# A change to a kernel

A Trainium2 kernel in raw Bass. Each change is traced through the code before it is run; then its result is given, and at the end why.

## The inputs

From the reference program:

~~~python
kernel_name = 'mk_gnn_ffn_d1_gnn_r8_b64d75'
~~~

The reference program's inputs, by name, type and shape:

~~~text
x: float32 [12500, 256]
src: int32 [200000]
dst: int32 [200000]
L0_gnn_W1: float32 [256, 256]
L0_gnn_b1: float32 [256]
L0_gnn_W2: float32 [256, 256]
L0_gnn_b2: float32 [256]
L0_gnn_eps: float32 []
L0_gnn_gamma: float32 [256]
L0_gnn_beta: float32 [256]
L0_ffn_gamma: float32 [256]
L0_ffn_beta: float32 [256]
L0_ffn_Wr: float32 [256, 8]
L0_ffn_br: float32 [8]
L0_ffn_W1: float32 [8, 256, 512]
L0_ffn_b1: float32 [8, 512]
L0_ffn_W2: float32 [8, 512, 256]
L0_ffn_b2: float32 [8, 256]
~~~

## The kernel

This version passes the check below. Parts that the changes do not touch are left out, as marked.

~~~python
from contextlib import ExitStack
import concourse.bass as bass
from concourse import mybir
F32, F16, I32, U32 = mybir.dt.float32, mybir.dt.float16, mybir.dt.int32, mybir.dt.uint32
ACT, ALU = mybir.ActivationFunctionType, mybir.AluOpType
AX_X = mybir.AxisListType.X
P = 128
D, KD = 256, 2
H, KH, E = 512, 4, 8
WPS = 4
STEPS = 25
WINDOWS = WPS * STEPS
# ... lines 13 to 16 left out
U = 4
G = 8
# ... lines 19 to 24 left out
TCOLS = TB * U + U
EPS = 1e-5
WSCALE = 64.0
CH = 10
CHUNKS = WINDOWS // CH
XB = 4
RW = 272
# ... lines 32 to 47 stand in the diff
    dve.wait_ge(chain, 1)
    dve.sem_inc(chain, -1)
    dve.tensor_scalar(hv, ve, -0.5, None, ALU.mult)
    dve.tensor_scalar(a.bitcast(I32), ve.bitcast(I32), 1, None, ALU.logical_shift_right).then_inc(chain, 1)
    dve.wait_ge(chain, 1)
    dve.sem_inc(chain, -1)
    dve.tensor_scalar(y.bitcast(I32), a.bitcast(I32), -1.0, RSQRT_SEED, ALU.mult, ALU.add).then_inc(chain, 1)
# ... lines 55 to 57 left out
def newton(dve, chain, y, tmp):
    _, hv, a = tmp
    dve.tensor_tensor(a, y, y, ALU.mult).then_inc(chain, 1)
    dve.wait_ge(chain, 1)
    dve.sem_inc(chain, -1)
    dve.tensor_tensor(a, a, hv, ALU.mult).then_inc(chain, 1)
    dve.wait_ge(chain, 1)
    dve.sem_inc(chain, -1)
    dve.scalar_tensor_tensor(out=y, in0=a, scalar=1.5, in1=y, op0=ALU.add, op1=ALU.mult).then_inc(chain, 1)
    dve.wait_ge(chain, 1)
    dve.sem_inc(chain, -1)
def gnn_moe_kernel(nc, x, src_cols, dst_cols, dst_rows, gW1, gb1, gW2, gb2, geps, ggamma, gbeta,
                   fgamma, fbeta, fWr, fbr, fW1, fb1, fW2, fb2, out):
    table = nc.dram_tensor("normed_rows", (ROWS, 2 * D), F16, kind="Internal").ap()
    xs = nc.dram_tensor("routed_rows", (XS_ROWS, RW), F32, kind="Internal").ap()
    with ExitStack() as ctx:
        def sb(name, shape, dt=F32):
            return ctx.enter_context(nc.sbuf_tensor(name, shape, dt))
        def sem(name):
            return ctx.enter_context(nc.semaphore(name))
        psum = ctx.enter_context(nc.psum_tensor("psum", [P, 8, 512], F32))
# ... lines 79 to 84 left out
        rounds = sb("rounds", [1, 8], I32)
# ... lines 86 to 103 left out
        pad_row = sb("pad_row", [P, RW])
        cnt = sb("cnt", [P, E])
        done = sb("done", [1, E])
# ... lines 107 to 110 left out
        pad_in = sem("pad_in")
        with ExitStack() as first:
            def fsb(name, shape, dt=F32):
                return first.enter_context(nc.sbuf_tensor(name, shape, dt))
# ... lines 115 to 135 left out
            cut_f = fsb("cut_f", [1, 3, 32])
# ... lines 137 to 141 left out
            x_free, stats_ready, high_ready, pair_ready = (
                first.enter_context(nc.semaphore(n)) for n in ("x_free", "stats_ready", "high_ready", "pair_ready"))
            h_free, pool_const, pool_chain = (
                first.enter_context(nc.semaphore(n)) for n in ("h_free", "pool_const", "pool_chain"))
            ends_ready, ends_turned, cols_ready, cols_turned = (
                first.enter_context(nc.semaphore(n)) for n in ("ends_ready", "ends_turned", "cols_ready", "cols_turned"))
# ... lines 148 to 154 left out
            def _(sp):
                for u in range(XB):
                    sp.dma_start(xin[u][:], x_chunk[u]).then_inc(x_in[u], 16)
                for dst, source in ((rows_i[:], dst_rows.rearrange("(c p u) e -> p c (u e)", p=P, u=U)),
                                    (dst_i[:], dst_cols)):
                    sp.dma_start(dst, source).then_inc(edges_in, 16)
                for c in range(CHUNKS):
                    if c + XB < CHUNKS:
                        sp.wait_ge(x_free, 1)
                        sp.sem_inc(x_free, -1)
                        sp.dma_start(xin[c % XB][:], x_chunk[c + XB]).then_inc(x_in[c % XB], 16)
                    sp.wait_ge(pair_ready, 1)
                    sp.sem_inc(pair_ready, -1)
                    sp.dma_start(table_chunk[c], pair[c % 2][:]).then_inc(pair_out[c % 2], 16)
# ... lines 169 to 175 stand in the diff
                        turn(XB * j + u, u)
                turn(CHUNKS - 2, 0)
            @block.gpsimd
            def _(pool):
                pool.memset(ident[:], 0.0)
# ... lines 181 to 255 left out
            def _(dve):
# ... lines 257 to 259 left out
                def moments(c0, u):
# ... lines 261 to 327 left out
                dve.tensor_tensor(nt_k[0:WINDOWS, :], ends_k[0:WINDOWS, 0:1], lo_k[0:WINDOWS, :],
                                  ALU.subtract).then_inc(chain, 1)
                settle()
                dve.tensor_scalar(nt_k[0:WINDOWS, :], nt_k[0:WINDOWS, :], 1.0, None, ALU.max).then_inc(chain, 1)
# ... lines 332 to 344 left out
                dve.tensor_tensor(keep[:, W1], hi[:, W1], lo[:, 0:WINDOWS - 1], ALU.is_equal).then_inc(chain, 1)
                settle()
                dve.tensor_tensor(keep, keep, tmp0, ALU.mult).then_inc(chain, 1)
                settle()
                dve.tensor_tensor(new, new, keep, ALU.subtract)
                dve.tensor_scalar(tmp0, hi, float(U), float(-TB * U), ALU.mult, ALU.add).then_inc(chain, 1)
                settle()
                dve.tensor_tensor(tmp0, tmp0, keep, ALU.mult)
                dve.tensor_tensor(hi, hi, keep, ALU.subtract).then_inc(chain, 1)
# ... lines 354 to 359 left out
                dve.tensor_copy(sums[:, 0, 64:64 + WINDOWS], new).then_inc(chain, 1)
                settle()
                for n in range(7):
                    dve.tensor_tensor(sums[:, (n + 1) % 2, 64:64 + WINDOWS], sums[:, n % 2, 64:64 + WINDOWS],
                                      sums[:, n % 2, 64 - (1 << n):64 + WINDOWS - (1 << n)], ALU.add).then_inc(chain, 1)
# ... lines 365 to 367 left out
                dve.tensor_scalar(cut_i[:, 1, 0:STEPS], upto[:, :, 3], float(G - 1), None, ALU.add).then_inc(chain, 1)
# ... lines 369 to 372 left out
                dve.tensor_copy(cut_f[:, 0:2, 0:STEPS], cut_i[:, :, 0:STEPS]).then_inc(chain, 1)
                settle()
                dve.tensor_tensor(cut_f[:, 2, 0:STEPS], cut_f[:, 0, 0:STEPS], cut_f[:, 1, 0:STEPS],
                                  ALU.min).then_inc(chain, 1)
                settle()
                dve.memset(cut_f[:, 2, 0:1], 0.0).then_inc(chain, 1)
                settle()
# ... lines 380 to 387 stand in the diff
                for i in range(SERVES):
                    ins = dve.tensor_scalar(at_f[:, i, 0:STEPS], upto[:, :, 2], float((i + 1) * APART), None, ALU.add)
                ins.then_inc(chain, 1)
                settle()
                dve.tensor_tensor(at_f[:, 0:SERVES, 0:STEPS], at_f[:, 0:SERVES, 0:STEPS],
                                  cap[:, 0:STEPS].unsqueeze(1).broadcast_to([1, SERVES, STEPS]), ALU.min)
                dve.tensor_scalar(cut_f[:, 0, 0:1], cut_f[:, 2, FFN_FROM:FFN_FROM + 1], float(G), None,
                                  ALU.mult).then_inc(chain, 1)
                settle()
                dve.tensor_copy(at_f[:, 0:SERVES, FFN_FROM:FFN_FROM + 1],
                                cut_f[:, 0, 0:1].unsqueeze(1).broadcast_to([1, SERVES, 1])).then_inc(chain, 1)
                settle()
                dve.tensor_tensor(serve_row[:, :, FFN_FROM + 1:STEPS], at_f[:, 0:SERVES, FFN_FROM + 1:STEPS],
                                  at_f[:, 0:SERVES, FFN_FROM:STEPS - 1], ALU.subtract).then_inc(chain, 1)
# ... lines 402 to 435 left out
        rows = sb("rows", [P, WPS, RW])
# ... lines 437 to 454 left out
        flush_row = sb("flush_row", [1, E], I32)
# ... lines 456 to 469 left out
        mA, mB = psum[:, 6, :], psum[:, 7, :]
        landed = [sem(f"landed{g}") for g in range(G)]
        idx_in = [sem(f"idx_in{g}") for g in range(G)]
        batch_ready = sem("batch_ready")
        batch_used = sem("batch_used")
        onehot_free = sem("onehot_free")
        onehot_ready = sem("onehot_ready")
        xw_free = sem("xw_free")
# ... lines 478 to 480 left out
        z_ready = sem("z_ready")
        z_free = sem("z_free")
        mA_free = sem("mA_free")
        mB_free = sem("mB_free")
# ... lines 485 to 488 left out
        scaled = sem("scaled")
# ... lines 490 to 496 left out
        tab_pe, tab_act, tab_free = sem("tab_pe"), sem("tab_act"), sem("tab_free")
        tile_dma = [sem(f"tile_dma{q}") for q in range(NT)]
# ... lines 499 to 512 left out
        applied = sem("applied")
        act_chain = sem("act_chain")
        b2_in = sem("b2_in")
        w_hi = sem("w_hi")
        stage_free = sem("stage_free")
# ... lines 518 to 525 stand in the diff
        x_step = x.rearrange("(a i p) d -> a p i d", i=WPS, p=P)
        out_step = out.rearrange("(a i p) d -> a p i d", i=WPS, p=P)
        rstd_step = rstd0[:].rearrange("p (a i) -> p i a", i=WPS)
        shift_step = shift0[:].rearrange("p (a i) -> p i a", i=WPS)
        stage = [ys[:, 4 * n:4 * n + 4, :].rearrange("p a n -> p (a n)") for n in range(2)]
        block = ctx.enter_context(nc.Block())
        def steps(eng, first_step, body, tail):
            first_step()
            body(1, 0)
            body(2, 1)
            with eng.Fori(0, (STEPS - 5) // 2) as j:
# ... lines 537 to 546 stand in the diff
            return slice(2 * (1 - p), 2 * (1 - p) + 2)
        def turn_slot(m):
            return 1 if m == 0 else 3 * m + 1
        def in_slot(m):
            return 3 * m + 3
# ... lines 552 to 554 left out
        def _(pool):
            n_before, n_adds, step = (pool.alloc_register(n) for n in ("n_before", "n_adds", "step"))
            until = [pool.alloc_register(f"until{i}") for i in range(SERVES)]
            more, last_out = pool.alloc_register("more"), pool.alloc_register("last_out")
            pool.wait_ge(pad_in, 16)
            def gather_batch(g):
                pool.wait_ge(idx_in[g], 16)
                pool.sem_inc(idx_in[g], -16)
                for j in range(U):
                    pool.indirect_dma_start(
                        ring[:, (g * U + j) * 2 * D:(g * U + j + 1) * 2 * D], None, table,
                        bass.IndirectOffsetOnAxis(ap=idx_now[:, g, j:j + 1], axis=0)).then_inc(landed[g], 16)
            def send(n, done=sent):
                i, j = n // 2, n % 2
                pool.indirect_dma_start(xs, bass.IndirectOffsetOnAxis(ap=pos[:, j, i:i + 1], axis=0),
                                        rows[:, i, :], None).then_inc(done, 16)
            def tile_added():
                pool.wait_ge(added, pool.snap(n_adds, min_val=1, max_val=1 << 9) * 16)
                pool.sem_inc(ys_free, 1)
            def add_tile(q):
                pool.wait_ge(ys_ready, 1)
                pool.sem_inc(ys_ready, -1)
                pool.indirect_dma_start(out, bass.IndirectOffsetOnAxis(ap=node[:, q:q + 1], axis=0),
                                        ys[:, q, :], None, compute_op=ALU.add).then_inc(added, 16)
                pool.reg_add(n_adds, n_adds, 1)
# ... lines 580 to 609 left out
            with pool.If(n > 0):
                with pool.Fori(0, n):
                    for g in range(G):
# ... lines 613 to 616 left out
                        for i in range(SERVES):
                            with pool.If(pool.snap(until[i]) <= 0):
                                serve(i)
                                at = pool.snap(step, min_val=FFN_FROM + 1, max_val=STEPS - 1)
# ... lines 621 to 627 left out
                        gather_batch(g)
            with pool.If(pool.snap(last_out) > 0):
                tile_added()
                pool.nop()
            for i in range(SERVES):
                with pool.If(pool.snap(until[i]) <= 0):
                    serve(i)
# ... lines 635 to 646 stand in the diff
        def _(sp):
            n_rounds = sp.value_load(rounds[0:1, 0:1], min_val=1, max_val=1 << 20)
            k, col, left = (sp.alloc_register(n) for n in ("window", "col", "left"))
            sp.reg_mov(k, 0)
            sp.reg_load(col, col_row[0:1, 0:1])
            sp.reg_load(left, new_row[0:1, 0:1])
            def fetch(g):
                with sp.If(sp.snap(left) <= 0):
                    sp.reg_add(k, k, 1)
                    at = sp.snap(k, min_val=0, max_val=WINDOWS + 1)
# ... lines 657 to 659 left out
                at = sp.snap(col, min_val=0, max_val=TCOLS - U)
                with nc.allow_non_contiguous_dma(reason="a few columns of indices"):
                    sp.dma_start(idx_now[:, g, :], src_cols[:, bass.ds(at, U)]).then_inc(idx_in[g], 16)
# ... lines 663 to 666 left out
            sp.sem_inc(batch_used, BEHIND - 1)
            with sp.Fori(0, n_rounds) as n:
                for g in range(G):
                    sp.wait_ge(landed[g], (n + 1) * (16 * U))
                    sp.sem_inc(batch_ready, 1)
                    sp.wait_ge(batch_used, 1)
                    sp.sem_inc(batch_used, -1)
# ... lines 674 to 685 stand in the diff
            left, now = pe.alloc_register("left"), pe.alloc_register("now")
            expert = [pe.alloc_register(f"expert{n}") for n in range(2)]
            RSTEP, OSTEP = U * 2 * D, U * P
            pe.reg_mov(held, (G - 1) * RSTEP)
            pe.reg_mov(spare, 0)
            def sum_batch(bank, start):
                pe.wait_ge(onehot_ready, 1)
                pe.sem_inc(onehot_ready, -1)
                at = pe.snap(spare, min_val=0, max_val=(G - 1) * OSTEP)
                row = pe.snap(held, min_val=0, max_val=(G - 1) * RSTEP)
                for j in range(U):
                    ins = pe.matmul(agg(bank), onehot[:, bass.ds(at + j * P, P)],
                                    ring[:, bass.ds(row + j * 2 * D, 2 * D)], start=start and j == 0, stop=False)
                    if j == 0 and not start:
                        ins.then_inc(batch_used, 1)
# ... lines 701 to 710 left out
            def sum_part(k, bank, most, first, last):
# ... lines 712 to 725 left out
            def sum_edges(k, bank):
                sum_part(k, bank, None, True, True)
            def turn_z(p, bank, free):
                pe.wait_ge(z_ready, 1 if p == 0 else 2)
                pe.sem_inc(z_ready, -(1 if p == 0 else 2))
# ... lines 731 to 741 left out
            def gnn1(p, bank, free):
                pe.wait_ge(zT_ready, 1)
                pe.sem_inc(zT_ready, -1)
                pe.wait_ge(free, 1)
                pe.sem_inc(free, -1)
                for j in range(KD):
                    for k in range(KD):
                        ins = pe.matmul(bank[:, j * D:(j + 1) * D], gW1s[:, k, j * P:(j + 1) * P], zT[:, k, :],
                                        start=(k == 0), stop=(k == KD - 1))
                ins.then_inc(to_act, 1)
            def gnn2(p, bank, free):
                pe.wait_ge(aT_ready, 1)
                pe.sem_inc(aT_ready, -1)
                pe.wait_ge(free, 1)
                pe.sem_inc(free, -1)
                for i in range(2):
                    for k in range(KD):
                        ins = pe.matmul(bank[:, i * D:(i + 1) * D], aT[p][:, k, i * P:(i + 1) * P], gW2s[:, k, :],
                                        start=(k == 0), stop=(k == KD - 1))
                ins.then_inc(to_dve, 1)
            def turn_x(p, bank, free):
# ... lines 763 to 772 left out
            def route():
                pe.wait_ge(xT_for_pe, 2)
                pe.sem_inc(xT_for_pe, -2)
                pe.wait_ge(mA_free, 1)
                pe.sem_inc(mA_free, -1)
                for i in range(WPS):
                    for k in range(KD):
                        ins = pe.matmul(mA[:, i * E:(i + 1) * E], xT32[:, k, i * P:(i + 1) * P], fWrs[:, k, :],
                                        start=(k == 0), stop=(k == KD - 1))
                ins.then_inc(to_dve, 1)
            def rank_rows():
# ... lines 784 to 795 left out
            def turn_tile(m):
                pe.wait_ge(tile_dma[m % NT], 16)
                pe.sem_inc(tile_dma[m % NT], -16)
                for k in range(KD):
                    ins = pe.transpose(xsT[:, k * P:(k + 1) * P], tile_in[:, m % NT, k * P:(k + 1) * P], ident[:])
                ins.then_inc(turned_tile, 1)
            def expert_in(m):
                pe.reg_load(expert[m % 2], tab[0:1, 1, m:m + 1])
                at = pe.snap(pe.snap(expert[m % 2], min_val=0, max_val=E - 1) * (KD * H))
# ... lines 805 to 815 left out
            def expert_out(m):
                e = pe.snap(expert[m % 2], min_val=0, max_val=E - 1)
                at = pe.snap(e * (KH * D))
# ... lines 819 to 830 left out
            def tiles(n):
                for m in range(NT):
                    if n == in_slot(m):
                        expert_in(m)
                    if n == turn_slot(m):
                        turn_tile(m)
                    if n == out_slot(m):
                        expert_out(m)
                if n == out_slot(NT - 1):
                    pe.sem_inc(tab_free, 1)
            def first_step():
                pe.wait_ge(opeps_ready, 1)
                pe.sem_inc(opeps_ready, -1)
                pe.sem_inc(mA_free, 1)
                pe.sem_inc(mB_free, 1)
                sum_edges(0, 0)
                sum_edges(1, 1)
                pe.wait_ge(z_ready, 1)
                pe.sem_inc(z_ready, -1)
# ... lines 850 to 853 left out
                sum_edges(3, 1)
                turn_z(1, mB, mB_free)
                gnn1(1, mB, mB_free)
                gnn2(1, mB, mB_free)
                sum_edges(4, 0)
                sum_edges(5, 1)
# ... lines 860 to 866 stand in the diff
                    if n == 0:
                        pe.wait_ge(z_ready, 1)
                        pe.sem_inc(z_ready, -1)
                        sum_edges(4 * b + 2, 0)
                        if not prepares(b):
                            pe.wait_ge(tab_pe, 1)
                            pe.sem_inc(tab_pe, -1)
# ... lines 874 to 884 left out
                    if n == 6:
                        gnn2(0, mB, mB_free)
                    if n == 8:
                        turn_z(1, mB, mB_free)
                    if n == 9:
                        gnn1(1, mB, mB_free)
# ... lines 891 to 899 stand in the diff
                        turn_x(1, mB, mB_free)
# ... lines 901 to 927 stand in the diff
            at_row = act.alloc_register("at_row")
            expert = [act.alloc_register(f"expert{n}") for n in range(2)]
            w_pieces = [(fW1[e].rearrange("(k p) h -> p k h", p=P), KD) for e in range(E)] + \
                       [(fW2[e].rearrange("(k p) d -> p k d", p=P), KH) for e in range(E)]
            tile_flat = tile_in[:].rearrange("p q d -> p (q d)")
            def load_x(b, s):
                act.dma_start(xw[s][:], x_step[STEPS - 1 - b]).then_inc(x_dma[s], 16)
            def norm_x(b, s, p):
# ... lines 936 to 945 left out
            def copy_zT(bank, free):
                act.wait_ge(to_act, 1)
                act.sem_inc(to_act, -1)
                act.activation(zT[:].rearrange("p k n -> p (k n)"), bank, ACT.Identity).then_inc(act_chain, 1)
                act.wait_ge(act_chain, 1)
                act.sem_inc(act_chain, -1)
                act.sem_inc(free, 1)
                act.sem_inc(zT_ready, 1)
            def relu_a(p, bank, free):
                act.wait_ge(to_act, 1)
                act.sem_inc(to_act, -1)
                for j in range(KD):
                    ins = act.activation(aT[p][:, j, :], bank[:, j * D:(j + 1) * D], ACT.Relu, bias=gb1s[:, j:j + 1])
                ins.then_inc(act_chain, 1)
                act.wait_ge(act_chain, 1)
                act.sem_inc(act_chain, -1)
                act.sem_inc(free, 1)
                act.sem_inc(aT_ready, 1)
            def copy_xT(p, bank, free):
                act.wait_ge(to_act, 1)
                act.sem_inc(to_act, -1)
                cols = slice(2 * p * P, 2 * (p + 1) * P)
                act.activation(xT32[:, :, cols], bank.rearrange("p (k n) -> p k n", k=KD),
                               ACT.Identity).then_inc(act_chain, 1)
                act.wait_ge(act_chain, 1)
                act.sem_inc(act_chain, -1)
                act.sem_inc(free, 1)
                act.sem_inc(xT_for_pe, 1)
            def apply(dst, v, ready):
                act.wait_ge(dev_ready, 1)
                act.sem_inc(dev_ready, -1)
                for i in range(WPS):
                    ins = act.activation(dst[:, i, 0:D], v[:, i, :], ACT.Identity, bias=small[:, 4, i:i + 1],
                                         scale=small[:, 3, i:i + 1])
                ins.then_inc(ready, 1)
            def gate_tanh():
                act.wait_ge(gap_ready, 1)
                act.sem_inc(gap_ready, -1)
                act.activation(tanh[:], gap[:], ACT.Tanh, scale=0.5).then_inc(tanh_ready, 1)
            def rows_are_sent(steps_so_far):
                act.wait_ge(sent, steps_so_far * (16 * 2 * WPS))
            def load_tile(m):
                act.reg_load(at_row, tab[0:1, 0, m:m + 1])
                at = act.snap(at_row, min_val=0, max_val=XS_ROWS - P)
# ... lines 990 to 994 left out
            def gelu(m):
                act.reg_load(expert[m % 2], tab[0:1, 1, m:m + 1])
                at = act.snap(act.snap(expert[m % 2], min_val=0, max_val=E - 1) * KH)
# ... lines 998 to 1006 left out
            def scale_out(m):
# ... lines 1008 to 1019 left out
            def tiles(n):
# ... lines 1021 to 1037 left out
            def store_y(b):
                act.wait_ge(y_done, 1)
                act.sem_inc(y_done, -1)
                act.dma_start(out_step[STEPS - 1 - b], y[:]).then_inc(out_dma, 16)
            def y_is_free():
                act.wait_ge(out_dma, 16)
                act.sem_inc(out_dma, -16)
                act.sem_inc(y_free, 1)
# ... lines 1046 to 1069 left out
            def first_step():
# ... lines 1071 to 1079 left out
                act.sem_inc(ys_free, NT)
# ... lines 1081 to 1086 left out
                norm_x(1, 1, 0)
                y_is_free()
                apply(t, r, applied)
                apply(t, y, applied)
                apply(rows, t, scaled)
                store_y(0)
# ... lines 1093 to 1107 stand in the diff
                    if n == 1:
                        copy_zT(mB, mB_free)
                        gate_tanh()
                    if n == 3:
                        relu_a(0, mB, mB_free)
                    if n == 8:
# ... lines 1114 to 1120 stand in the diff
                    if n == 15:
                        apply(t, r, applied)
                    if n == 22:
                        apply(t, y, applied)
                        store_y(b)
                    if n == 27:
                        rows_are_sent(b)
                        apply(rows, t, scaled)
# ... lines 1129 to 1156 stand in the diff
        def _(dve):
            spare, tile, left, now = (dve.alloc_register(n) for n in ("spare", "tile", "left", "now"))
            dve.reg_mov(spare, 0)
            def settle():
                dve.wait_ge(chain, 1)
                dve.sem_inc(chain, -1)
            def onehot_batch(half):
# ... lines 1164 to 1166 left out
                at = dve.snap(tile, min_val=0, max_val=TCOLS - U)
# ... lines 1168 to 1173 left out
            def open_window(k, half):
                dve.reg_load(tile, held_row[0:1, bass.ds(k, 1)])
                dve.reg_load(left, new_row[0:1, bass.ds(k, 1)])
                dve.tensor_scalar(iota_k[:, half, :], iota16[:], base[:, bass.ds(k, 1)], None, ALU.add).then_inc(chain, 1)
                settle()
                onehot_batch(half)
                dve.reg_load(tile, col_row[0:1, bass.ds(k, 1)])
# ... lines 1181 to 1184 left out
            def onehots_part(half, most, first):
                dve.reg_alu(now, left, 1 << 20 if most is None else most, ALU.min)
                dve.reg_alu(left, left, now, ALU.subtract)
                n = dve.snap(now, min_val=0, max_val=1 << 20)
                if first:
                    onehot_batches(half, n)
                else:
                    with dve.If(n > 0):
                        onehot_batches(half, n)
            def onehots(k, half):
                open_window(k, half)
                onehots_part(half, None, True)
            def add_z(j):
# ... lines 1198 to 1205 left out
                dve.scalar_tensor_tensor(out=z[:, i, :], in0=hw[:, i, :], scalar=opeps[:, 0:1],
                                         in1=agg(j % 2)[:, 0:D], op0=ALU.mult, op1=ALU.add).then_inc(chain, 1)
                settle()
                dve.tensor_tensor(z[:, i, :], z[:, i, :], agg(j % 2)[:, D:2 * D], ALU.add).then_inc(z_ready, 1)
            def residual(p, bank, free):
# ... lines 1211 to 1222 left out
            def moments(v):
                for i in range(WPS):
                    ins = dve.bn_stats(bstats[:, i, :], v[:, i, :])
                ins.then_inc(chain, 1)
                settle()
                for i in range(WPS):
                    ins = dve.bn_aggr(bmv[:, i, :], bstats[:, i, :])
                ins.then_inc(chain, 1)
                settle()
            tmp = [small[:, n, 0:WPS] for n in range(3)]
            def deviations_1():
                rsqrt_seed(dve, chain, rstd, bmv[:, :, 1], tmp)
            def deviations_2():
                newton(dve, chain, rstd, tmp)
                newton(dve, chain, rstd, tmp)
                dve.scalar_tensor_tensor(out=shift, in0=bmv[:, :, 0], scalar=-1.0, in1=rstd,
                                         op0=ALU.mult, op1=ALU.mult).then_inc(dev_ready, 1)
            def over_i(a):
                return a.unsqueeze(1).broadcast_to([P, WPS, D])
            def ln_gamma():
                dve.wait_ge(applied, 1)
                dve.sem_inc(applied, -1)
                dve.tensor_tensor(t[:], t[:], over_i(ggs[:]), ALU.mult).then_inc(chain, 1)
                settle()
            def ln_beta():
                dve.tensor_tensor(t[:], t[:], over_i(gbs[:]), ALU.add).then_inc(chain, 1)
                settle()
            def add_x(s):
                dve.wait_ge(y_free, 1)
                dve.sem_inc(y_free, -1)
                dve.scalar_tensor_tensor(out=y[:], in0=t[:], scalar=0.0, in1=xw[s][:], op0=ALU.max,
                                         op1=ALU.add).then_inc(chain, 1)
                settle()
                dve.sem_inc(xw_free, 1)
                dve.sem_inc(y_done, 1)
            def second_moments():
                dve.wait_ge(applied, 1)
                dve.sem_inc(applied, -1)
                moments(t)
            def affine_rows():
                dve.wait_ge(scaled, 1)
                dve.sem_inc(scaled, -1)
                dve.tensor_tensor(rows[:, :, 0:D], rows[:, :, 0:D], over_i(fgB[:]), ALU.mult).then_inc(chain, 1)
                settle()
                dve.tensor_tensor(rows[:, :, 0:D], rows[:, :, 0:D], over_i(fbB[:]), ALU.add).then_inc(xn_ready, 1)
            def top_two():
# ... lines 1269 to 1285 left out
            def choose():
                for j in range(2):
                    ins = dve.tensor_tensor(mask[:, j], iota_f[:, 0:E].unsqueeze(1).broadcast_to([P, WPS, E]),
                                            top_f[:, :, j:j + 1].broadcast_to([P, WPS, E]), ALU.is_equal)
                ins.then_inc(chain, 1)
                settle()
                dve.tensor_tensor(both[:].rearrange("p (i e) -> p i e", i=WPS), mask[:, 0], mask[:, 1],
                                  ALU.add).then_inc(mask_ready, 1)
            def gates():
# ... lines 1295 to 1308 left out
            def places():
# ... lines 1310 to 1312 left out
                dve.tensor_tensor(rank[:], mA[:, 0:n].rearrange("p (i e) -> p i e", i=WPS),
                                  cnt[:].unsqueeze(1).broadcast_to([P, WPS, E]), ALU.add).then_inc(chain, 1)
# ... lines 1315 to 1317 left out
                dve.tensor_tensor(cnt[:], cnt[:], mA[:, n:n + E], ALU.add).then_inc(chain, 1)
                settle()
                dve.sem_inc(mA_free, 1)
# ... lines 1321 to 1323 left out
            def pick_tiles(nt, whole):
                dve.wait_ge(tab_free, 2)
                dve.sem_inc(tab_free, -2)
                full, upto, before, c0, c1, d = (tf[:, n, :] for n in range(6))
                if whole:
                    dve.tensor_tensor(ti[:], cnt[0:1, :], done[:], ALU.subtract).then_inc(chain, 1)
                else:
                    dve.scalar_tensor_tensor(out=ti[:], in0=cnt[0:1, :], scalar=float(P - 1), in1=done[:],
                                             op0=ALU.add, op1=ALU.subtract).then_inc(chain, 1)
# ... lines 1333 to 1338 left out
                dve.tensor_tensor(sq, full.unsqueeze(1).broadcast_to([1, E, E]), lower8[:], ALU.mult).then_inc(chain, 1)
# ... lines 1340 to 1345 left out
                dve.tensor_tensor(sq, upto.unsqueeze(1).broadcast_to([1, nt, E]),
                                  iota_f[0:1, 0:nt].unsqueeze(2).broadcast_to([1, nt, E]), ALU.is_le).then_inc(chain, 1)
# ... lines 1348 to 1350 left out
                dve.scalar_tensor_tensor(out=spot[:, 0:E], in0=before, scalar=float(-P), in1=done[:], op0=ALU.mult,
                                         op1=ALU.add).then_inc(chain, 1)
                settle()
                sq = tsq[:, 0:nt, :]
                dve.tensor_tensor(d, c1, c0, ALU.subtract)
                dve.tensor_scalar(tab[:, 1, 0:nt], te[:, 0, 0:nt], float(E - 1), None, ALU.min)
# ... lines 1357 to 1363 stand in the diff
                settle()
                dve.scalar_tensor_tensor(out=tab[:, 0, 0:nt], in0=iota_f[0:1, 0:nt], scalar=float(P),
                                         in1=te[:, 1, 0:nt], op0=ALU.mult, op1=ALU.add).then_inc(chain, 1)
                settle()
                dve.sem_inc(tab_pe, 1)
                dve.sem_inc(tab_act, 1)
            def low_tile(m):
                dve.wait_ge(xhi_ready, 1)
                dve.sem_inc(xhi_ready, -1)
                dve.tensor_tensor(xlo[:], xsT, xhi[:], ALU.subtract).then_inc(xlo_ready, 1)
            def rest_of_gelu(m):
                dve.wait_ge(g_ready, 1)
                dve.sem_inc(g_ready, -1)
                dve.tensor_tensor(hid_lo[m % 2][:], g32[m % 2][:], hid_hi[m % 2][:], ALU.subtract).then_inc(lo_ready, 1)
            def tiles(n):
                for m in range(NT):
                    if n == in_slot(m) + 1:
                        rest_of_gelu(m)
                for m in range(NT):
                    if n == turn_slot(m):
                        low_tile(m)
            def weight_lo(n):
# ... lines 1386 to 1389 left out
                dve.scalar_tensor_tensor(out=lo[:, part], in0=stage[n % 2], scalar=WSCALE,
                                         in1=hi[:, part], op0=ALU.mult, op1=ALU.subtract).then_inc(stage_free, 1)
# ... lines 1392 to 1417 left out
            def first_step():
                dve.sem_inc(onehot_free, G)
                dve.sem_inc(z_free, 2)
                dve.sem_inc(tab_free, 2)
                dve.memset(ring[:, (G - 1) * U * 2 * D:G * U * 2 * D], 0.0)
                ids = rows.bitcast(I32)[:, :, AT_ID]
                dve.memset(rows[:], 0.0).then_inc(chain, 1)
# ... lines 1425 to 1452 left out
                deviations_2()
                second_moments()
                deviations_1()
                deviations_2()
                add_z(0)
                add_z(1)
# ... lines 1459 to 1465 stand in the diff
                    else:
                        tiles(n)
                    if n == 1:
                        top_two()
                        choose()
# ... lines 1471 to 1500 left out
                    if n == 23:
                        second_moments()
                    if n == 24:
                        deviations_1()
                    if n == 25:
                        deviations_2()
                    if n == 27:
# ... lines 1508 to 1528 stand in the diff
                        top_two()
                        choose()
                    if n == 2:
# ... lines 1532 to 1543 stand in the diff
    import concourse.bacc as bacc
    from concourse.bass_utils import run_bass_kernel_spmd
    nodes = inputs["x"].shape[0]
    x = np.zeros((ROWS, D), np.float32)
    x[:nodes] = inputs["x"]
# ... lines 1549 to 1569 left out
~~~

## The check

Each version is built for the chip and then run in the instruction-level simulator with its race detector on. The run must end, and the outputs must be finite and agree with the reference within bounds. A version can fail by a data race, a semaphore race, a deadlock, NaN or inf, wrong values, a read of memory that it has not written, or a refusal by the build. The simulator fills memory that was never written with NaN and refuses most reads of bytes that still belong to an earlier tile.

## Change 1, to the kernel above

~~~diff
--- before.py
+++ after.py
@@ -32,16 +32,18 @@
 AT_GATE, AT_ID = D, D + E
 CAP = ROWS + P
 NT = 8
-TAIL = 23
+FLUSH, TAIL = 24, 15
+EARLY = 4
 FFN_FROM = 3
-XS_ROWS = E * CAP + TAIL * P
+XS_ROWS = E * CAP + FLUSH * P
 SLOTS = 32
 NPIECES = 2 * E
 SERVES = 4
 APART = 2
 PARTS = ((12, 2), (15, 2), (18, 2), (21, 3), (24, 4), (28, None))
 RSQRT_SEED = float(0x5F3759DF)
-assert TAIL * P <= 2 * P * (WINDOWS - 4 * (STEPS - FFN_FROM + 1) + 4) + E * (P - 1)
+assert FLUSH * P > 2 * P * WPS * (STEPS - 1) - NT * P * (STEPS - 1 - FFN_FROM + 1) + E * (P - 1) - P
+assert FLUSH % NT == 0 and (TAIL + 1) * P > 2 * P * WPS + E * (P - 1)
 def rsqrt_seed(dve, chain, y, var, tmp):
     ve, hv, a = tmp
     dve.tensor_scalar(ve, var, EPS, None, ALU.add).then_inc(chain, 1)
@@ -169,7 +171,7 @@
                 sp.wait_ge(pad_ready, 1)
                 sp.sem_inc(pad_ready, -1)
                 sp.dma_start(xs[E * CAP:XS_ROWS, :].rearrange("(t p) d -> p t d", p=P),
-                             pad_row[:].unsqueeze(1).broadcast_to([P, TAIL, RW])).then_inc(pad_in, 16)
+                             pad_row[:].unsqueeze(1).broadcast_to([P, FLUSH, RW])).then_inc(pad_in, 16)
             def over_chunks(eng, turn):
                 with eng.Fori(0, CHUNKS // XB) as j:
                     for u in range(0, XB, 2):
@@ -380,8 +382,10 @@
                 dve.tensor_tensor(rounds[:, 1:FFN_FROM + 1], cut_f[:, 2, 1:FFN_FROM + 1], cut_f[:, 2, 0:FFN_FROM],
                                   ALU.subtract)
                 dve.tensor_copy(rounds[:, 0:1], cut_f[:, 1, STEPS - 1:STEPS])
-                dve.tensor_tensor(rounds[:, FFN_FROM + 1:FFN_FROM + 2], cut_f[:, 1, STEPS - 1:STEPS],
+                dve.tensor_tensor(rounds[:, FFN_FROM + 1:FFN_FROM + 2], cut_f[:, 2, STEPS - 1:STEPS],
                                   cut_f[:, 2, FFN_FROM:FFN_FROM + 1], ALU.subtract)
+                dve.tensor_tensor(rounds[:, FFN_FROM + 2:FFN_FROM + 3], cut_f[:, 1, STEPS - 1:STEPS],
+                                  cut_f[:, 2, STEPS - 1:STEPS], ALU.subtract)
                 cap = at_f[:, SERVES, :]
                 dve.tensor_copy(cap[:, 0:STEPS - 1], upto[:, 1:STEPS, 0])
                 dve.tensor_copy(cap[:, STEPS - 1:STEPS], upto[:, STEPS - 1, 3:4])
@@ -518,8 +522,8 @@
         weights_ready = sem("weights_ready")
         pe_chain = sem("pe_chain")
         opeps_ready = sem("opeps_ready")
-        flush_ready = sem("flush_ready")
-        flush_in = sem("flush_in")
+        flush_ready, last_flush_ready = sem("flush_ready"), sem("last_flush_ready")
+        flush_in, last_flush_in = sem("flush_in"), sem("last_flush_in")
         x_dma = [sem(f"x_dma{s}") for s in range(2)]
         out_dma = sem("out_dma")
         w_dma = [sem(f"w_dma{s}") for s in range(2)]
@@ -537,10 +541,7 @@
                 for u in range(2):
                     body(2 * j + 3 + u, u)
             body(STEPS - 2, 0)
-            body(STEPS - 1, 1)
             tail()
-        def is_last(b):
-            return isinstance(b, int) and b == STEPS - 1
         def prepares(b):
             return isinstance(b, int) and b < FFN_FROM
         def halves(p):
@@ -635,12 +636,32 @@
                     if i == SERVES - 1:
                         tile_added()
                     pool.nop()
+            pool.reg_load(n_before, rounds[0:1, FFN_FROM + 2:FFN_FROM + 3])
+            n = pool.snap(n_before, min_val=0, max_val=1 << 20)
+            for r in range(EARLY):
+                with pool.If(n > r):
+                    for g in range(G):
+                        gather_batch(g)
+                        if r + g > 0:
+                            tile_added()
+                        add_tile(g)
+                    pool.nop()
+            with pool.If(n > EARLY):
+                with pool.Fori(EARLY, n):
+                    for g in range(G):
+                        gather_batch(g)
+            for r in range(EARLY):
+                with pool.If(n <= r):
+                    for g in range(G):
+                        if r + g > 0:
+                            tile_added()
+                        add_tile(g)
+                    pool.nop()
+            tile_added()
             wait_places()
             for n in range(2 * WPS):
-                add_tile(n)
                 send(n)
-                tile_added()
-            for m in range(NT + TAIL):
+            for m in range(TAIL):
                 add_tile(m % NT)
                 tile_added()
         @block.sync
@@ -674,12 +695,12 @@
                     fetch((g - BEHIND) % G)
             for g in range(G - BEHIND):
                 sp.wait_ge(idx_in[g], 16)
-            sp.wait_ge(flush_ready, 1)
-            sp.sem_inc(flush_ready, -1)
+            sp.wait_ge(last_flush_ready, 1)
+            sp.sem_inc(last_flush_ready, -1)
             for e in range(E):
                 sp.reg_load(col, flush_row[0:1, e:e + 1])
                 at = sp.snap(col, min_val=0, max_val=E * CAP - P)
-                sp.dma_start(xs[bass.ds(at, P), :], pad_row[:]).then_inc(flush_in, 16)
+                sp.dma_start(xs[bass.ds(at, P), :], pad_row[:]).then_inc(last_flush_in, 16)
         @block.tensor
         def _(pe):
             held, spare = pe.alloc_register("held"), pe.alloc_register("spare")
@@ -860,7 +881,6 @@
                 turn_x(0, mA, mA_free)
                 turn_x(1, mB, mB_free)
             def body(b, s):
-                last = is_last(b)
                 if isinstance(b, int) and b == FFN_FROM - 1:
                     pe.sem_inc(f2_free, 1)
                 for n in range(SLOTS):
@@ -891,9 +911,9 @@
                     if n == 11:
                         gnn2(1, mB, mB_free)
                     for i, (at, most) in enumerate(PARTS):
-                        if n == at and not last:
+                        if n == at:
                             sum_part(4 * b + 4, 0, most, i == 0, most is None)
-                    if n == 30 and not last:
+                    if n == 30:
                         sum_edges(4 * b + 5, 1)
                     if n == 31:
                         turn_x(0, mA, mA_free)
@@ -901,27 +921,55 @@
                 if isinstance(b, int) and b == FFN_FROM - 1:
                     pe.wait_ge(weights_ready, 1)
                     pe.sem_inc(weights_ready, -1)
-            def tail():
-                pe.sem_inc(batch_used, G)
+            def more_tiles(count, beside):
+                pe.wait_ge(tab_pe, 1)
+                pe.sem_inc(tab_pe, -1)
+                turn_tile(0)
+                for m in range(count):
+                    expert_in(m)
+                    beside()
+                    if m + 1 < count:
+                        turn_tile(m + 1)
+                    if m > 0:
+                        expert_out(m - 1)
+                expert_out(count - 1)
+                pe.sem_inc(tab_free, 1)
+            def last_body():
+                k = WINDOWS - 1
                 for n in range(SLOTS):
                     if n == 0:
+                        pe.wait_ge(z_ready, 1)
+                        pe.sem_inc(z_ready, -1)
+                        sum_edges(k - 1, 0)
                         pe.wait_ge(tab_pe, 1)
                         pe.sem_inc(tab_pe, -1)
+                    if n == 3:
+                        gnn1(0, mB, mB_free)
                     tiles(n)
                     if n == 1:
                         route()
+                        turn_z(0, mB, mB_free)
                     if n == 2:
                         rank_rows()
-                pe.wait_ge(tab_pe, 1)
-                pe.sem_inc(tab_pe, -1)
-                turn_tile(0)
-                for m in range(TAIL):
-                    expert_in(m)
-                    if m + 1 < TAIL:
-                        turn_tile(m + 1)
-                    if m > 0:
-                        expert_out(m - 1)
-                expert_out(TAIL - 1)
+                    if n == 4:
+                        sum_part(k, 1, 4, True, False)
+                    if n == 6:
+                        gnn2(0, mB, mB_free)
+                    if n > 4 and n % 3 == 0 and n <= in_slot(NT - 1):
+                        sum_part(k, 1, 1, False, False)
+                more_tiles(FLUSH, lambda: sum_part(k, 1, 1, False, False))
+                sum_part(k, 1, None, False, True)
+                pe.sem_inc(batch_used, G)
+                turn_z(1, mB, mB_free)
+                gnn1(1, mB, mB_free)
+                gnn2(1, mB, mB_free)
+                turn_x(0, mA, mA_free)
+                turn_x(1, mB, mB_free)
+            def tail():
+                last_body()
+                route()
+                rank_rows()
+                more_tiles(TAIL, lambda: None)
             steps(pe, first_step, body, tail)
         @block.scalar
         def _(act):
@@ -1093,15 +1141,13 @@
                 copy_xT(0, mA, mA_free)
                 copy_xT(1, mB, mB_free)
             def body(b, s):
-                last = is_last(b)
                 for n in range(SLOTS):
                     if prepares(b):
                         prepare(b, n)
                     if n == 0:
-                        if not last:
-                            act.wait_ge(xw_free, 1)
-                            act.sem_inc(xw_free, -1)
-                            load_x(b + 1, s)
+                        act.wait_ge(xw_free, 1)
+                        act.sem_inc(xw_free, -1)
+                        load_x(b + 1, s)
                         norm_x(b, 1 - s, 1)
                     if not prepares(b):
                         tiles(n)
@@ -1114,7 +1160,7 @@
                         copy_zT(mB, mB_free)
                     if n == 9:
                         relu_a(1, mB, mB_free)
-                    if n == 13 and not last:
+                    if n == 13:
                         norm_x(b + 1, s, 0)
                     if n == 14:
                         y_is_free()
@@ -1129,28 +1175,60 @@
                     if n == 31:
                         copy_xT(0, mA, mA_free)
                         copy_xT(1, mB, mB_free)
-            def tail():
-                for n in range(SLOTS):
-                    tiles(n)
-                    if n == 1:
-                        gate_tanh()
+            def flush_lists():
+                act.wait_ge(flush_ready, 1)
+                act.sem_inc(flush_ready, -1)
+                for e in range(E):
+                    act.reg_load(at_row, flush_row[0:1, e:e + 1])
+                    at = act.snap(at_row, min_val=0, max_val=E * CAP - P)
+                    act.dma_start(xs[bass.ds(at, P), :], pad_row[:]).then_inc(flush_in, 16)
+            def more_tiles(count):
                 act.wait_ge(tab_act, 1)
                 act.sem_inc(tab_act, -1)
-                rows_are_sent(STEPS)
-                act.wait_ge(flush_in, 16 * E)
-                act.sem_inc(flush_in, -16 * E)
                 for m in range(NT):
                     load_tile(m)
                 high_tile(0)
-                for m in range(TAIL):
+                for m in range(count):
                     gelu(m)
-                    if m + 1 < TAIL:
+                    if m + 1 < count:
                         high_tile(m + 1)
                     if m > 0:
                         scale_out(m - 1)
-                        if m - 1 + NT < TAIL:
+                        if m - 1 + NT < count:
                             load_tile(m - 1 + NT)
-                scale_out(TAIL - 1)
+                scale_out(count - 1)
+                act.sem_inc(tab_free, 1)
+            def last_body():
+                b, s = STEPS - 1, 1
+                for n in range(SLOTS):
+                    if n == 0:
+                        norm_x(b, 1 - s, 1)
+                    tiles(n)
+                    if n == 1:
+                        copy_zT(mB, mB_free)
+                        gate_tanh()
+                    if n == 2:
+                        flush_lists()
+                    if n == 3:
+                        relu_a(0, mB, mB_free)
+                rows_are_sent(b)
+                act.wait_ge(flush_in, 16 * E)
+                more_tiles(FLUSH)
+                copy_zT(mB, mB_free)
+                relu_a(1, mB, mB_free)
+                y_is_free()
+                apply(t, r, applied)
+                apply(t, y, applied)
+                store_y(b)
+                apply(rows, t, scaled)
+                copy_xT(0, mA, mA_free)
+                copy_xT(1, mB, mB_free)
+            def tail():
+                last_body()
+                gate_tanh()
+                rows_are_sent(STEPS)
+                act.wait_ge(last_flush_in, 16 * E)
+                more_tiles(TAIL)
                 act.wait_ge(out_dma, 16)
             steps(act, first_step, body, tail)
         @block.vector
@@ -1357,7 +1435,11 @@
                 dve.tensor_tensor(sq, iota_f[0:1, 0:E + 1].unsqueeze(1).broadcast_to([1, nt, E + 1]),
                                   te[:, 0, 0:nt].unsqueeze(2).broadcast_to([1, nt, E + 1]), ALU.is_equal).then_inc(chain, 1)
                 settle()
-                dve.scalar_tensor_tensor(out=done[:], in0=d, scalar=float(P), in1=done[:], op0=ALU.mult, op1=ALU.add)
+                if whole:
+                    dve.scalar_tensor_tensor(out=done[:], in0=d, scalar=float(P), in1=done[:], op0=ALU.mult,
+                                             op1=ALU.add)
+                else:
+                    dve.tensor_copy(done[:], cnt[0:1, :])
                 dve.tensor_tensor(sq, sq, spot[:].unsqueeze(1).broadcast_to([1, nt, E + 1]), ALU.mult).then_inc(chain, 1)
                 settle()
                 dve.tensor_reduce(te[:, 1, 0:nt], sq, AX_X, ALU.add).then_inc(chain, 1)
@@ -1459,7 +1541,6 @@
                 affine_rows()
                 onehots(6, 0)
             def body(b, s):
-                last = is_last(b)
                 for n in range(SLOTS):
                     if prepares(b):
                         prepare(b, n)
@@ -1508,21 +1589,28 @@
                         affine_rows()
                     if n == 31 and not (isinstance(b, int) and b + 1 < FFN_FROM):
                         pick_tiles(NT, True)
-                    if not last:
-                        for i, (at, most) in enumerate(PARTS):
-                            if n == at - 2:
-                                if i == 0:
-                                    open_window(4 * b + 4, 0)
-                                onehots_part(0, most, i == 0)
-                        if n == 29:
-                            add_z(0)
-                        if n == 28:
-                            onehots(4 * b + 5, 1)
-                        if n == 31:
-                            add_z(1)
-                        if n == 31:
-                            onehots(4 * b + 6, 0)
-            def tail():
+                    for i, (at, most) in enumerate(PARTS):
+                        if n == at - 2:
+                            if i == 0:
+                                open_window(4 * b + 4, 0)
+                            onehots_part(0, most, i == 0)
+                    if n == 29:
+                        add_z(0)
+                    if n == 28:
+                        onehots(4 * b + 5, 1)
+                    if n == 31:
+                        add_z(1)
+                        onehots(4 * b + 6, 0)
+            def more_tiles(count, beside):
+                pick_tiles(count, False)
+                low_tile(0)
+                for m in range(count):
+                    beside()
+                    rest_of_gelu(m)
+                    if m + 1 < count:
+                        low_tile(m + 1)
+            def last_body():
+                k = WINDOWS - 1
                 for n in range(SLOTS):
                     tiles(n)
                     if n == 1:
@@ -1532,12 +1620,39 @@
                         gates()
                         places()
                         dve.tensor_copy(flush_row[:], cnt[0:1, :]).then_inc(flush_ready, 1)
-                pick_tiles(TAIL, False)
-                low_tile(0)
-                for m in range(TAIL):
-                    rest_of_gelu(m)
-                    if m + 1 < TAIL:
-                        low_tile(m + 1)
+                        open_window(k, 1)
+                        onehots_part(1, 4, True)
+                    if n == 3:
+                        add_z(2)
+                    if n > 2 and n % 3 == 1 and n + 2 <= in_slot(NT - 1):
+                        onehots_part(1, 1, False)
+                    if n == 6:
+                        residual(0, mB, mB_free)
+                more_tiles(FLUSH, lambda: onehots_part(1, 1, False))
+                onehots_part(1, None, False)
+                add_z(3)
+                residual(1, mB, mB_free)
+                moments(r)
+                deviations_1()
+                deviations_2()
+                ln_gamma()
+                ln_beta()
+                add_x(0)
+                moments(y)
+                deviations_1()
+                deviations_2()
+                second_moments()
+                deviations_1()
+                deviations_2()
+                affine_rows()
+            def tail():
+                last_body()
+                top_two()
+                choose()
+                gates()
+                places()
+                dve.tensor_copy(flush_row[:], cnt[0:1, :]).then_inc(last_flush_ready, 1)
+                more_tiles(TAIL, lambda: None)
             steps(dve, first_step, body, tail)
 def kernel(**inputs):
     import numpy as np
~~~

### Trace

1. The diff, in order.
- Constants: FLUSH=24, TAIL=15, EARLY=4; `XS_ROWS` grows from 23 to 24 pad tiles; two new asserts.
- Pad DMA: repeats FLUSH times.
- `rounds`: index 4 now ends at `cut_f[2,24]`; index 5 holds the remainder.
- Semaphores: `last_flush_ready` and `last_flush_in` are added.
- `steps`: no longer runs body 24; `is_last` goes.
- Pool: 32 adds interleaved with the remaining gathers, then 8 sends, then 15 adds.
- SP: its flush uses the new semaphores.
- PE, ACT, DVE: `last_body` and `more_tiles` split window 99 among the tiles of body 24 and 24 flush tiles. ACT issues the first flush.
- `pick_tiles`: `done` becomes `cnt` when not whole.

2. Asserts. 2·128·4·24 = 24576; bodies 3..24 remove 8·128·22 = 22528; 2048+1016-128 = 2936 < 3072. 24 % 8 = 0, and 16·128 = 2048 > 1024+1016 = 2040. If an earlier pick found no 8 whole tiles, at most 1016 rows stay behind it, and one more step gives 2040. Capacity is enough in both flushes.

3. Tile totals. Producers make 8 + 24 + 15 = 47. Pool adds 4·8 + 15 = 47. For each r exactly one of `n > r` and `n <= r` runs, and the fast ones come first, so slots go 0..7 four times. `tile_added` is skipped only at r=g=0 and is called once after, so 32 adds meet 32 `ys_free` increments. FLUSH ends at slot 7 and the last tail begins at slot 0; the m%2 buffers keep parity.

4. Window 99 parts. DVE takes 4 at n=2, then 1 at n=4,7,...,22: seven. PE takes 4 at n=4, then 1 at n=6,9,...,24 (`in_slot(7)`=24): seven. Both add 24 in FLUSH and then None. The counts agree on each trip, and a DVE part precedes its PE part by two slots.

5. Can gather and tile order deadlock? Let the early loop stop at x batches past window 98. Waiting for tile m, Pool has gathered x+m+1. In FLUSH, `expert_out(m-1)` follows `beside()` m, so PE has consumed m+12 of window 99 before Pool's tile m+7, when Pool has gathered x+m+8. So x of about 4 is needed unless window 99 has ended. The formula is `cut_f[2]`, the minimum of a left-out row and ceil(upto3/8). A minimum is useful only if that row reaches beyond window 98, but the printed lines do not fix x. The forced serves test `until[i] <= 0` for points up to upto2+8, capped at upto3, and depend on the same cut. This stays the main unseen number.

6. Can Pool gather too far ahead? A fetch for a batch needs PE to have released the one eight back. Pool asks for x+m while PE can run some eight tiles ahead on `ys_free`, having consumed about m+12. The padding batches of the last round are at most 7, and they need only real batches to be used. `pe.sem_inc(batch_used, G)` arriving after FLUSH therefore does not close a cycle with the early rounds. Leftover rounds beyond EARLY are gathered after tile 31, when PE is free to do the None part.

7. PSUM. Bank 1 is opened at n=4 after `turn_z(0)` took the second `z_ready`, so `add_z(1)` has read it. Other matmuls meanwhile use mB and tile banks. The Trainium skill's PSUM page says that a `first_mm` clears bits of its own 2 KiB bank only, so mB work at n=6 leaves the open sum in `agg(1)` alone. z_ready totals 1+1+2, matched by four `add_z`.

8. mB chain. `turn_z(0)` n=1, `copy_zT` ACT n=1, `gnn1` n=3, `relu_a` n=3, `gnn2` n=6, DVE `residual(0)` n=6 frees it. ACT blocks at n=2 in `flush_lists` for `flush_ready`; DVE sends that after `places`, which needs PE n=2 and `gate_tanh` at ACT n=1, all earlier. No circle. The second half runs in the same order after FLUSH on all three engines.

9. First flush writes pads at cnt..cnt+127; step 24's sends later write there. Are they ordered? ACT waits `flush_in` 128, loads, and its results reach DVE through `g_ready`; DVE `places` in the tail follows and Pool waits for places. FLUSH reads are ordered by that same chain. The second `flush_row` copy also comes after ACT's register loads. SP's pads use their own semaphore, and ACT waits for its 128.

10. `done`: the copy follows the settle after `spot` read it, replacing a write at the same place. With done=cnt the second pick begins at the first new row, so no row is added twice.

11. `tab_free`: ACT and PE each increment after every table; DVE takes 2 per pick. Tables need 24 columns where 23 served; the allocations are left out.

12. x data: body 23 loads x(24) into slot 0; `norm_x(24,0,1)` and `add_x(0)` use slot 0. `applied` twice, `scaled` once, `y_done` once, matched in order.

13. Output store against adds. `y_is_free` for store 23 now stands after FLUSH, whose tiles may add to those rows. Old body 24 waited at n=14. Is it unsafe? Store 23 leaves in body 23 at slot 22. Before any FLUSH add come the rest of that body, all last-body tiles, places and the loads, far more than one 512 KiB store needs. No printed wait on `out_dma` orders them. The store of step 24 against the TAIL adds has the same form: its only printed wait is the last `act.wait_ge(out_dma, 16)`, and that held for the old kernel also, which passed the detector. The new 24 gap is shorter but still spans apply, affine, transposes, routing, sends and loads. A doubt remains, but that pair passed.

14. Operands. `rounds` index 5 is inside [1, 8]; the subtraction has the same types as its neighbour. ACT may issue DMAs. `Fori(EARLY, n)` runs only if n > 4.

15. Weighing. No certain fault follows from the printed lines. The riskiest new order is step 5's: a cut too near window 98 would hang Pool and PE. Second is the missing store wait of step 13. Counts, pads, parity and banks close, the new access to xs by ACT's `wait_ge(flush_in, 16 * E)`. The forecast is that the version passes, with a hang as the likeliest alternative.

Verdict before the run: it passes the check (chance of passing: 67 in 100).

### Result

The version failed with a semaphore race.

~~~text
SemaphoreRace: PE (I-22805) increments semaphore 141:batch_used from 1 to 9 and is not ordered after SP (I-5497)'s wait for it >= 1, which can be met by PE (I-22758) (incremented it to 1) and also by this update: on hardware the wait may pass after either.
~~~

## Trying a fix

The message sets `pe.sem_inc(batch_used, G)`, PE's I-22805, whose 8 take the count from 1 to 9, against SP's wait I-5497, which PE's I-22758 can meet alone. I-22758 is likely the last `ins.then_inc(batch_used, 1)` of window 99, which lands when its matmul completes. The change put the bulk increment straight after `sum_part(k, 1, None, False, True)`. PE has issued those matmuls by then, but no wait shows them complete, and nothing orders SP's wait before it. The old tail came after a whole body with `turn_z`, whose `z_ready` waits ordered the sums. The repair can put the increment after the counted ones. The wait for two `z_ready` in `turn_z(1, mB, mB_free)` does: `add_z(3)` reads the finished sum first. No other bulk `batch_used` increment is printed on PE.

~~~diff
--- before.py
+++ after.py
@@ -960,6 +960,6 @@
                 more_tiles(FLUSH, lambda: sum_part(k, 1, 1, False, False))
                 sum_part(k, 1, None, False, True)
+                turn_z(1, mB, mB_free)
                 pe.sem_inc(batch_used, G)
-                turn_z(1, mB, mB_free)
                 gnn1(1, mB, mB_free)
                 gnn2(1, mB, mB_free)
~~~

After the swap, every matmul increment of `batch_used` precedes `add_z(3)`, and its `z_ready` precedes the 8. The totals stay. `turn_z(1)` needs DVE past FLUSH and `mB` freed by `residual(0)`, not the 8 extra counts, since the real batches should release the last fetches; so no new circle is likely. The unseen cut and the late wait for store 23 could still show a hang or race that this error hid. Chance of passing: 77 in 100.

The patched version passed the check.

The run confirms that the credit after `turn_z(1, mB, mB_free)` satisfies the check; the patched version was not run on a chip. The order is cured, and all of the change is kept. The 8 now wait for both `z_ready` counts. That `turn_z` also waits for `mB`, that `add_z(3)` waits for the finished sum, and that no fetch needs the 8 earlier, rests on left-out lines. After `gnn1(1, mB, mB_free)` would likely serve too.

## Why change 1 failed

An increment that a wait did not count is safe when it is ordered after the wait, or after the increments which that wait counted. This is how the check treats a wait for at least a count. Before the change, the second of these likely held through body 24's own `turn_z(1, mB, mB_free)`, though the lines that sum window 99 there are left out, and the patch restores it for window 99.

On a chip, the Trainium skill's PSUM page says a sequencer semaphore operation can fire while a matmul is in flight. The eight credits might then release a ring row still being read; harm is possible, not run.

The trace in hindsight. Step 6 is the one that fell short, and step 15 carried the gap on: it ranked a hang and the missing store wait as the risks and did not name this semaphore. The run did not refute what step 6 says about cycles. It quoted `pe.sem_inc(batch_used, G)` and asked only whether it closes a cycle with the early rounds. It never asked which SP wait the eight could meet beside the matmul's own +1.

The printed code gives the cue: SP waits `>= 1` and subtracts 1, and PE has two kinds of increment on the one semaphore.

Step 13 named a second worry, store 23 against the flush adds with no printed wait on `out_dma`. The repair moves only the credit, so the patched version still has that code and the check accepted it. Step 5's feared hang did not appear in the patched version. The part counts in step 4 recount correctly.

To carry over. When a bulk `sem_inc` is moved next to matmuls that credit the same semaphore, check that it is ordered after each consumer wait that it could meet, or after the completion of the matmuls whose credits that wait counts, not only that the totals agree.
